# A change to a kernel

A Trainium2 kernel in raw Bass. Each change is traced through the code before it is run; then its result is given, and at the end why.

## The inputs

From the reference program:

~~~python
kernel_name = 'mk_flamingo_gated_d1_seqx_r8_d10e80'
~~~

The reference program's inputs, by name, type and shape:

~~~text
x: float32 [32, 64, 512]
ctx_4096: float32 [32, 64, 512]
g_xattn: float32 [1]
g_ffn: float32 [1]
L0_xattn_Wq: float32 [512, 4096]
L0_xattn_Wk: float32 [512, 1024]
L0_xattn_Wv: float32 [512, 1024]
L0_xattn_Wo: float32 [4096, 512]
L0_xattn_q_norm_w: float32 [128]
L0_xattn_k_norm_w: float32 [128]
L0_ffn_gate_w: float32 [513, 3]
L0_ffn_gate_b: float32 [3]
L0_ffn_w1: float32 [3, 512, 512]
L0_ffn_b1: float32 [3, 512]
L0_ffn_w2: float32 [3, 512, 512]
L0_ffn_b2: float32 [3, 512]
~~~

## The kernel

This version passes the check below. Parts that the changes do not touch are left out, as marked.

~~~python
import concourse.bass as bass
from concourse import mybir
from contextlib import ExitStack
B, S, D = 32, 64, 512
HEADS, KVH, HD = 32, 8, 128
GRP = HEADS // KVH
NE = 3
P = 128
CH = D // P
NB = P // S
CELLS = 4
QUARTERS = B // (NB * CELLS)
ITS = KVH // 2
NIT = QUARTERS * ITS
GATED = (QUARTERS - 1) * ITS
UNITS = 2 * CELLS
NUNIT = NIT * UNITS
# ... lines 18 to 29 left out
SETS = ((0, (QUARTERS - 1) * CELLS), ((QUARTERS - 1) * CELLS, CELLS))
# ... lines 31 to 33 left out
XBUF = 4
ROW_AT, ROWS = {}, 0
# ... lines 36 to 38 left out
def flamingo_block(nc, x, ctx_rows, g_xattn, g_ffn, wq, wk, wv, wo, qnw, knw, gate_w, gate_b, w1, b1, w2, b2, consts, x2_dram, p_dram, q_dram, out):
# ... lines 40 to 52 left out
    with es:
# ... lines 54 to 66 left out
        gw_sb = gw_all.rearrange("p (d e) -> p d e", e=NE)
# ... lines 68 to 115 left out
        hg = sb("hg", [P, n12, NE])
        hgt = sb("hgt", [P, 2, NE])
        gate_stat = sb("gate_stat", [P, 2, 6]), sb("gate_mom", [P, 5, 2]), sb("gate_mean", [P, 2]), sb("gate_vare", [P, 2]), sb("gate_minus", [P, 2])
        gate_mean, gate_vare = gate_stat[2:4]
        gate_rstd = sb("gate_rstd", [P, 2])
        gate_shift = sb("gate_shift", [P, 2])
        gw_sum = sb("gw_sum", [P, NE])
        gwl = sb("gwl", [P, NE])
        gb = sb("gb", [P, NE])
        slot_t = [sb(f"slot_t{k}", [1, 2 * n], i32) for k, n in enumerate(TILES)]
        pick_t = [sb(f"pick_t{k}", [1, 2 * n], i32) for k, n in enumerate(TILES)]
        def scratch(region, n):
# ... lines 128 to 140 left out
            out = {"rt": [take(n) for _ in range(19)], "r3": [take(n, NE) for _ in range(8)], "pick": take(2, n, NE),
                   "both": take(n, NE), "gate": take(n, NE), "own": take(2, n, NE),
# ... lines 143 to 158 left out
        after = sb("after", [P, 3 * 4 * PIECE])
        b2_sb, gw_late, set_two, junk_a, junk_d = (after[:, a:b] for a, b in (
            (0, NE * D), (NE * D, 2 * NE * D), (2 * NE * D, 3 * NE * D), (9 * D, 10 * D), (10 * D, 11 * D)))
        gw_late_v = gw_late.rearrange("p (d e) -> p d e", e=NE)
        homes = [scratch(y_free, SETS[0][1]), scratch(set_two, SETS[1][1])]
        def bank(name, n=1):
            return es.enter_context(nc.psum_tensor("ps_" + name, [P, n * 512], fp32))
        ps_q, ps_kv, ps_tq, ps_s, ps_tp, ps_o, ps_y = (bank(n, 2 if n == "kv" else 1) for n in ("q", "kv", "tq", "s", "tp", "o", "y"))
# ... lines 167 to 170 left out
        q_bank = [ps_kv1 if s in (5, 7) else ps_q[:, :] for s in range(UNITS)]
# ... lines 172 to 182 left out
        y_next, x2_out = sem("y_next"), sem("x2_out")
        q_done, kv_done, tk_done, s_done, o_done, y_done = (sem(n) for n in (
            "q_done", "kv_done", "k_transposed", "scores_done", "o_done", "y_done"))
        q_sq, q_eps, q_pow, q_set, q_turn, q_out, q_in = (sem(n) for n in (
# ... lines 187 to 192 left out
        g_stats, g_mom, g_eps, g_norm, g_pow, g_copy, g_dot, g_abs, w_sum, g_kept, gw_in, gw_in2, f_bias, b1_in, b2_in, s_rows = (sem(n) for n in (
            "gate_stats", "gate_moments", "gate_eps", "gate_rstd", "gate_shift", "gate_row_copied", "gate_dots", "gate_strength", "gate_w_sum", "gate_kept",
# ... lines 195 to 205 left out
        def wait(eng, s, value):
            if not isinstance(value, int) or value > 0:
                eng.wait_ge(s, value)
        def since(it, s, back):
            return not isinstance(it, int) or it * UNITS + s >= back
        def prep_stage(it, q):
            if q == QUARTERS - 1:
                return -UNITS
# ... lines 214 to 218 left out
        def piece_home(t, it, j):
            last = isinstance(it, int) and it == NIT - 1
# ... lines 221 to 225 left out
            if last:
                first = (kvt_hi if t is w_hi else kvt_lo)
# ... lines 228 to 256 left out
        def kvt_cell(t, par, cell):
            if isinstance(cell, int):
                v = t[:, (par * CELLS + cell) * TILE:(par * CELLS + cell + 1) * TILE]
            else:
                v = t[:, bass.ds(par * CELLS * TILE + cell * TILE, TILE)]
            return v.rearrange("p (c n) -> p c n", c=CH)
        def prep_dst(t, par, cell, src):
            v = kvt_cell(t, par, cell)
            if src == 1:
                return v[:, :, S:3 * S]
            return v.rearrange("p c (r s) -> p c r s", r=4)[:, :, 0:4:3, :]
        def as_fp32(a):
            return a.bitcast(fp32)
        def bank_rows(b, src):
            v = b.rearrange("p (c t) -> p c t", c=CH)
            return v if src == 1 else v.rearrange("p c (b s) -> p c b s", b=NB)
        first_bank = ((ps_y, ps_tp, ps_y, ps_y), (ps_tq, ps_s, ps_o, ps_o))
        def set_of(t):
            return (0, t) if t < TILES[0] else (1, t - TILES[0])
        def kind(n):
            return (n + n // 2) % 2
        def expert_of(eng, n):
            k, t = set_of(n // 2)
            eng.wait_ge(tab_set, k + 1)
            at = kind(n) * TILES[k] + t
            return eng.value_load(pick_t[k][0:1, at:at + 1], min_val=kind(n), max_val=kind(n) + 1)
        def iterations(eng, body):
            body(0, 0)
            with eng.Fori(1, ITS) as it:
                body(it, 0)
            for q in range(1, QUARTERS - 1):
                with eng.Fori(q * ITS, (q + 1) * ITS) as it:
                    body(it, q)
            with eng.Fori(GATED, NIT - 2) as it:
                body(it, QUARTERS - 1)
            body(NIT - 2, QUARTERS - 1)
            body(NIT - 1, QUARTERS - 1)
        def gated(it, q):
            if q in (1, 2):
                return ((it - ITS, it - q * ITS),)
            if q == QUARTERS - 1 and not isinstance(it, int):
# ... lines 298 to 304 stand in the diff
        block = es.enter_context(nc.Block())
        @block.sync
        def _(sp):
            def cols(t, c, n, first):
                return t[:, c, first:first + n] if isinstance(first, int) else t[:, c, bass.ds(first, n)]
            def load_piece(it, j):
                n = FIRST + it * TURNS + j
                gp, coming = ((it + k) % ITS if isinstance(it, int) else sp.snap((it + k) % ITS) for k in range(2))
                if not isinstance(it, int) or n >= FIRST + RING:
                    sp.wait_ge(w_lo_set, n - RING + 1 - FIRST_LO)
                else:
                    sp.wait_ge(first_lo if n % 2 else w_lo_set, n % RING // 2 + 1)
                dst = raw[:, j % RING, :]
                last = isinstance(it, int) and it == NIT - 1
                if j < 4:
                    src = cols(wq_v, j, PIECE, gp * (2 * PIECE) + PIECE)
                elif j < 8:
                    src = out_rows(gp * (2 * GRP) + j - 4)
                elif last and j < 12:
                    src = w1_v[:, j - 8, :]
                elif last and j < 16:
                    src = out_rows(gp * (2 * GRP) + GRP + j - 12)
                elif last:
                    src = w1_v[:, CH + j - 16, :] if j < 20 else w2_v[:, j - 20, :]
                elif j < 16:
                    if j < 12:
                        src = cols(wq_v, j - 8, PIECE, coming * (2 * PIECE))
                    else:
                        src = kv_src(j - 12, coming)
                        dst = dst.rearrange("p (c n) -> p c n", c=2)
                else:
                    src = out_rows(gp * (2 * GRP) + GRP + j - 16)
                sp.dma_start(dst, src).then_inc(ld[j % RING], 16)
            def out_rows(r):
# ... lines 339 to 343 left out
            def row(t, cell):
                return t[:, cell, :] if isinstance(cell, int) else t[:, bass.ds(sp.snap(cell), 1), :].rearrange("p a d -> p (a d)")
            def load_x(it):
# ... lines 347 to 349 left out
                sp.dma_start(xrow, row(x_rows, p)).then_inc(xrow_in, 16)
            def load_ctx(it):
                p = it + CELLS
                sp.wait_ge(xn_set, p + 1)
                sp.dma_start(xrow, row(c_rows, p)).then_inc(crow_in, 16)
            def load_y(q):
                sp.wait_ge(x2_out, 16 * (q - 1))
                sp.wait_ge(g_kept, 1 + CELLS * (q - 1))
                sp.dma_start(y[:, q % 2 * CELLS:(q % 2 + 1) * CELLS, :], x_rows[:, q * CELLS:(q + 1) * CELLS, :]).then_inc(y_next, 16)
            def store_y(q):
                sp.wait_ge(y_added, (q + 1) * (UNITS * ITS))
# ... lines 361 to 370 left out
            def put_q(turned, half):
                sp.wait_ge(q_turn, turned)
# ... lines 373 to 379 left out
            def unit_loads(it, s):
                if since(it, s, 1):
                    turned = it * UNITS + s if isinstance(it, int) else sp.snap(it * UNITS + s)
                    get_q(turned, (s + 1) % 2)
                coming = [(it, j) for j in pieces_of(it, s + 1)] if s < UNITS - 1 else [(it + 1, j) for j in pieces_of(it + 1, 0)]
                if isinstance(it, int) and (it == 0 and s == 0 or it == NIT - 1 and s == UNITS - 1):
                    coming = []
                if since(it, s, 2):
                    turned = it * UNITS + s - 1 if isinstance(it, int) else sp.snap(it * UNITS + (s - 1))
# ... lines 389 to 391 left out
                if since(it, s, 2):
                    get_p(turned, s % 2)
                put_q(it * UNITS + s + 1 if isinstance(it, int) else sp.snap(it * UNITS + (s + 1)), s % 2)
                for where, j in coming[1:]:
                    load_piece(where, j)
            def iteration_loads(it, ctx=True, x=True, y_of=None):
                for s in range(UNITS):
                    unit_loads(it, s)
                    if y_of is not None and s == 2:
# ... lines 401 to 413 left out
            def store_tile(t):
                k, at = set_of(t)
                half = P // NB
                for b in range(NB):
                    r = sp.value_load(slot_t[k][0:1, NB * at + b:NB * at + b + 1], min_val=0, max_val=B - 1)
                    sp.wait_ge(t_y, 2 * t + 2)
                    wait(sp, t_out, 16 * (NB * t + b))
# ... lines 421 to 432 left out
            for s in range(UNITS):
                unit_loads(0, s)
                if s == 2:
                    load_x(0)
                    sp.dma_start(y[:, CELLS:2 * CELLS, :], x_rows[:, CELLS:2 * CELLS, :]).then_inc(y_next, 16)
# ... lines 438 to 444 left out
            with sp.Fori(1, ITS) as it:
                iteration_loads(it)
            iteration_loads(ITS)
            store_y(0)
            with sp.Fori(ITS + 1, 2 * ITS) as it:
                iteration_loads(it)
            iteration_loads(2 * ITS, y_of=2)
            store_y(1)
            with sp.Fori(2 * ITS + 1, GATED - 1) as it:
# ... lines 454 to 458 left out
            for s in range(UNITS):
# ... lines 460 to 467 left out
            for s in range(UNITS):
# ... lines 469 to 514 left out
        def _(pool):
# ... lines 516 to 528 left out
            def gate_power(c, n):
                pool.wait_ge(g_eps, c + 1)
                pow_(gate_rstd[:, 0:n], gate_vare[:, 0:n], n).then_inc(g_norm, 1)
                pool.wait_ge(g_norm, c + 1)
                nc.gpsimd.tensor_tensor(gate_shift[:, 0:n], gate_stat[4][:, 0:n], gate_rstd[:, 0:n], ALU.mult).then_inc(g_pow, 1)
            def gate_keep(k, j):
                pool.wait_ge(g_dot, k * NE + NE)
# ... lines 536 to 540 left out
            def iteration(it, q):
                for s in range(UNITS):
                    i = it * UNITS + s
# ... lines 544 to 557 left out
                    cells = gated(it, q)
                    if cells and s == stats_unit(q):
                        gate_power(it - ITS, len(cells))
                    for j, (k, _cell) in enumerate(cells):
# ... lines 562 to 580 left out
        def _(act_e):
# ... lines 582 to 588 left out
            def q_part(i, s):
                act_e.wait_ge(q_done, i + 1)
                wait(act_e, q_out, 16 * i)
                for g in range(GRP):
                    last = nc.scalar.activation(q_blocks[:, g * HD:(g + 1) * HD], q_bank[s][:, g * HD:(g + 1) * HD], ACT.Square,
                                                accum_out=ssq[:, 0, g:g + 1])
                last.then_inc(q_sq, 1)
            def p_high(m):
                act_e.wait_ge(p_in, 64 * (m + 1))
                wait(act_e, o_done, m)
# ... lines 599 to 603 left out
            def kv_part(it, c):
                act_e.wait_ge(kv_done, it * CELLS + c + 1)
                for b in range(NB):
                    for hh in range(2):
                        last = nc.scalar.activation(khat[:, b, hh, :], kv_all[:, 0, b, hh, :], ACT.Square,
                                                    accum_out=ssk[:, 0, b * 2 + hh:b * 2 + hh + 1])
                last.then_inc(k_sq, 1)
                nc.scalar.activation(v_hi[:, c, :, :, :], kv_all[:, 1, :, :, :], ACT.Copy, scale=tanh_x).then_inc(vhi_set, 1)
            def softmax(m):
                act_e.wait_ge(max_set, m + 1)
                wait(act_e, p_turn, m)
                for r in range(GRP):
                    last = nc.scalar.activation(prob[:, r, :], ps_s[:, r * HD:(r + 1) * HD], ACT.Exp,
                                                bias=nmax[:, r:r + 1], accum_out=rsum[:, r:r + 1])
                last.then_inc(exp_set, 1)
            def first_turned(cell, src):
                turned, hi_set = ((ctx_t, ctx_hi), (lat_t, lat_hi))[src]
                act_e.wait_ge(turned, cell + 1)
                nc.scalar.activation(prep_dst(kvt_hi, 0, cell, src), bank_rows(first_bank[src][cell][:, :], src), ACT.Copy).then_inc(hi_set, 1)
            def gate_strength(c, k, j, row):
# ... lines 624 to 626 left out
                nc.scalar.activation(xn, row, ACT.Abs, scale=gate_rstd[:, j:j + 1], bias=gate_shift[:, j:j + 1],
                                     accum_out=asum[:, bass.ds(act_e.snap(k), 1)]).then_inc(g_abs, 1)
            def iteration(it, q):
                start = isinstance(it, int) and it == 0
                for s in range(UNITS):
                    i = it * UNITS + s
                    if since(it, s, 2):
                        softmax(i - 2)
                    q_part(i, s)
                    if since(it, s, 3):
# ... lines 637 to 643 left out
                    for j, (k, cell) in enumerate(gated(it, q)):
                        if s == strength_unit(j):
                            at = act_e.snap(cell + (q - 1) % 2 * CELLS)
                            gate_strength(it - ITS, k, j, y[:, bass.ds(at, 1), :].rearrange("p a d -> p (a d)"))
# ... lines 648 to 654 left out
                    if since(it, s, 3):
# ... lines 656 to 662 left out
            def late_strength(c):
                act_e.wait_ge(l_norm, c + 1)
                wait(act_e, l_abs, c)
                nc.scalar.activation(junk_a, h[:, c, :], ACT.Abs, accum_out=asum[:, c:c + 1]).then_inc(l_abs, 1)
            def h_high(t):
                act_e.wait_ge(t_hturn, t + 1)
                wait(act_e, t_up, 2 * t - 2)
                nc.scalar.activation(hT_hi[t % 2], h_bank, ACT.Copy).then_inc(t_hhi, 1)
            def a_high(n):
                act_e.wait_ge(t_turn, n + 1)
                wait(act_e, t_down, n - 1)
                nc.scalar.activation(aT_hi[n % 2], turn_bank[n % 2], ACT.Copy).then_inc(t_ahi, 1)
            def functions(n):
                t, b = n // 2, n % 2
                act_e.wait_ge(t_b1, n + 1)
                wait(act_e, t_turn, n - 1)
# ... lines 679 to 681 left out
                for dst, f, on in (one[::-1], two[::-1], two, one)[n % 4]:
                    last = nc.scalar.activation(dst, t1[b], f, scale=on)
                last.then_inc(t_act, 1)
            act_e.dma_start(ident, consts[:, 0:P]).then_inc(s_cst, 16)
            act_e.dma_start(y[:, CELLS, :], c_rows[:, 0, :]).then_inc(c_in[0], 16)
            for k, a in enumerate((g_xattn, g_ffn)):
                act_e.dma_start(small[:, k:k + 1], a.partition_broadcast(P)).then_inc(s_par, 16)
            for k, a in enumerate((qnw, knw)):
# ... lines 690 to 741 left out
        def _(dve):
            V = nc.vector
            def moments(n, summed, squared, done, count, homes_=(bnst, mom, mean, vare)):
                bnst, mom, mean, vare = homes_[:4]
                stat = bnst[:, 0:n, :].rearrange("p c (k t) -> p c k t", k=2)
                dve.wait_ge(summed, count + 1)
                V.tensor_tensor(mom[:, 0, 0:n], stat[:, :, 0, 1], stat[:, :, 1, 1], ALU.add)
                V.tensor_tensor(mom[:, 1, 0:n], stat[:, :, 0, 1], stat[:, :, 1, 1], ALU.subtract)
                V.tensor_tensor(mom[:, 2, 0:n], stat[:, :, 0, 2], stat[:, :, 1, 2], ALU.add).then_inc(squared, 1)
                dve.wait_ge(squared, 2 * count + 1)
                V.tensor_scalar(mean[:, 0:n], mom[:, 0, 0:n], 0.5, None, ALU.mult)
                V.tensor_scalar(mom[:, 3, 0:n], mom[:, 2, 0:n], 1.0 / D, LN_EPS, ALU.mult, ALU.add)
                V.tensor_tensor(mom[:, 4, 0:n], mom[:, 1, 0:n], mom[:, 1, 0:n], ALU.mult).then_inc(squared, 1)
                dve.wait_ge(squared, 2 * count + 2)
                if len(homes_) > 4:
                    V.tensor_scalar(homes_[4][:, 0:n], mean[:, 0:n], -1.0, None, ALU.mult)
                V.scalar_tensor_tensor(vare[:, 0:n], mom[:, 4, 0:n], 0.25, mom[:, 3, 0:n], ALU.mult, ALU.add).then_inc(done, 1)
            def ln_stats(p, row):
                V.bn_stats(bnst[:, 0, :], row).then_inc(st_a, 1)
                moments(1, st_a, st_b, st_c, p)
            def ln_apply(p, row, dst):
                dve.wait_ge(ln_pow, p + 1)
                V.tensor_scalar(dst, row, mean[:, 0:1], rstd[:, 0:1], ALU.subtract, ALU.mult).then_inc(xn_set, 1)
# ... lines 765 to 768 left out
            def first_low(cell, src):
                hi_set, lo_set = ((ctx_hi, ctx_lo), (lat_hi, lat_lo))[src]
                dve.wait_ge(hi_set, cell + 1)
                V.tensor_tensor(prep_dst(kvt_lo, 0, cell, src), bank_rows(first_bank[src][cell][:, :], src),
                                as_fp32(prep_dst(kvt_hi, 0, cell, src)), ALU.subtract).then_inc(lo_set, 1)
# ... lines 774 to 788 left out
            def turn_q(i, s):
                dve.wait_ge(q_set, i + 1)
                turn_blocks(q_bank[s], q_blocks).then_inc(q_turn, 1)
# ... lines 792 to 794 left out
            def o_low(m):
                dve.wait_ge(oThi_set, m + 1)
                V.tensor_tensor(oT_lo[:, :, :, :], ps_o[:, :].rearrange("p (b g s) -> p g b s", b=NB, g=GRP),
                                as_fp32(oT_hi[:, :, :, :]), ALU.subtract).then_inc(oTlo_set, 1)
            def k_turned(it, c):
                dve.wait_ge(tk_done, it * CELLS + c + 1)
                V.tensor_scalar(kT[:, c, :, :, :].rearrange("p b h k -> p (b h k)"), ps_kv0, kw, None, ALU.mult).then_inc(kT_set, 1)
            def k_sum_v_low(it, c):
                n = it * CELLS + c + 1
                dve.wait_ge(k_sq, n)
                V.tensor_scalar(ssk[:, 1, :], ssk[:, 0, :], RMS_EPS * HD, None, ALU.add).then_inc(k_eps, 1)
                dve.wait_ge(vhi_set, n)
                V.scalar_tensor_tensor(v_lo[:, c, :, :, :], kv_all[:, 1, :, :, :], tanh_x, as_fp32(v_hi[:, c, :, :, :]),
                                       ALU.mult, ALU.subtract).then_inc(vlo_set, 1)
            def scale_k(it, c):
                dve.wait_ge(k_pow, it * CELLS + c + 1)
                V.tensor_tensor(khat[:, :, :, :], kv_all[:, 0, :, :, :],
                                ssk[:, 2, :].rearrange("p (b h) -> p b h", h=2).unsqueeze(3).to_broadcast([P, NB, 2, HD]),
                                ALU.mult).then_inc(k_set, 1)
            def row_max(m):
                dve.wait_ge(s_done, m + 2)
                V.tensor_reduce(nmax[:, :], ps_s[:, :].rearrange("p (r k) -> p r k", r=GRP), AX.X, ALU.max,
                                negate=True).then_inc(max_set, 1)
            def normalise(m):
                dve.wait_ge(exp_set, m + 1)
                V.reciprocal(rinv[:, :], rsum[:, :]).then_inc(inv_set, 1)
                dve.wait_ge(inv_set, m + 1)
                V.tensor_tensor(prob, prob, rinv[:, :].unsqueeze(2).to_broadcast([P, GRP, HD]), ALU.mult).then_inc(p_set, 1)
            def turn_p(m):
                dve.wait_ge(p_set, m + 1)
                wait(dve, p_out, 16 * m)
                turn_blocks(ps_tp[:, :], p_blocks).then_inc(p_turn, 1)
            def add_y(m, slot):
                dve.wait_ge(y_done, m + 1)
                yt = y[:, slot, :] if isinstance(slot, int) else y[:, bass.ds(slot, 1), :].rearrange("p a d -> p (a d)")
                V.tensor_tensor(yt, ps_y[:, :], yt, ALU.add).then_inc(y_added, 1)
# ... lines 831 to 841 stand in the diff
                    dve.wait_ge(y_added, cell + (q * (UNITS * ITS) - CELLS + 1))
                    if not j:
                        dve.wait_ge(g_kept, k + 1)
                if e or j:
                    dve.wait_ge(g_dot, k * NE + e)
                V.tensor_scalar(ps_tq[:, :], row, 1.0, None, ALU.mult).then_inc(g_copy, 1)
                dve.wait_ge(g_copy, k * NE + (e + 1))
                V.tensor_tensor_reduce(out=ps_tq[:, :], in0=ps_tq[:, :], in1=gw_sb[:, :, e], scale=1.0, scalar=0.0,
                                       op0=ALU.mult, op1=ALU.add, accum_out=hgt[:, j, e:e + 1]).then_inc(g_dot, 1)
            def gate_weights(k):
                dve.wait_ge(gw_in, 16)
                V.tensor_reduce(gw_sum[:, :], gw_sb.rearrange("p d e -> p e d"), AX.X, ALU.add).then_inc(w_sum, 1)
            links = [0]
            def link(ins):
                links[0] += 1
                ins.then_inc(chain, 1)
                dve.wait_ge(chain, links[0])
            def bc(a):
                return a.unsqueeze(2).to_broadcast([P, a.shape[1], NE])
            def be(a, n):
                return a.unsqueeze(1).to_broadcast([P, n, NE])
            def router_sums(k):
                G, n = homes[k], SETS[k][1]
                dve.wait_ge(r_sum, k + 1)
                dve.wait_ge(x2_out, 48)
                V.tensor_scalar(G["rt"][0], sum_bank[k][:, 0:n], 1.0 / ((S - VIS) * D), None, ALU.mult)
                V.tensor_scalar(G["rt"][1], sum_bank[k][:, n:2 * n], 1.0 / (VIS * D), 1e-8, ALU.mult, ALU.add).then_inc(r_taken, 1)
            def router_logits(k):
                G, n = homes[k], SETS[k][1]
                rt, r3 = G["rt"], G["r3"]
                dve.wait_ge(r_taken, 2 * k + 1)
                dve.wait_ge(f_bias, 32)
                if k:
                    dve.wait_ge(l_dot, CELLS * NE)
# ... lines 876 to 891 left out
            def router_scores(k):
                G = homes[k]
# ... lines 894 to 898 left out
            def router_top(k):
                G = homes[k]
                rt, r3, pick = G["rt"], G["r3"], G["pick"]
                score, rank = r3[5], r3[6]
                s0, s1, s2 = (score[:, :, e] for e in range(NE))
# ... lines 904 to 913 left out
                V.tensor_scalar(G["both"], rank, 2.0, None, ALU.not_equal)
                link(V.tensor_scalar(pick[:, 1, :, :], rank, 1.0, None, ALU.is_equal))
                V.tensor_reduce(rt[12], score, AX.X, ALU.max).then_inc(r_top, 1)
            def router_gates(k):
                G = homes[k]
# ... lines 919 to 927 left out
            def picked(k):
# ... lines 929 to 931 left out
                V.tensor_copy(G["own"], b[:, 0:2 * n * NE].rearrange("p (k c e) -> p k c e", k=2, c=n))
                at = [2 * n * NE + half * n * NE for half in range(2)]
                for half in range(2):
                    all_ = b[0:32, at[half]:at[half] + n * NE].rearrange("p (c e) -> p c e", e=NE)
                    last = V.tensor_copy(G["eq"][:, half, 0:n], all_[:, :, 0])
                    last = V.tensor_copy(G["eq"][:, half, n:2 * n], all_[:, :, 2])
                last.then_inc(r_taken, 1)
# ... lines 939 to 970 left out
                link(V.tensor_reduce(G["rank"], square, AX.X, ALU.add))
            def sort_slots(k):
                G, n, m = homes[k], SETS[k][1], 2 * SETS[k][1]
                link(V.tensor_tensor(G["eq"], across(G["cls"], 2), along(row_of("classes"), m), ALU.is_equal))
                link(V.tensor_reduce(G["count"], G["eq"], AX.X, ALU.add))
                link(V.tensor_tensor(G["odds"], along(G["count"], n), across(row_of("odds")[:, 0:n], 2), ALU.is_equal))
                link(V.tensor_reduce(G["odd"], G["odds"], AX.X, ALU.add))
                V.scalar_tensor_tensor(G["pad0"], G["cls"], 0.0, G["odd"][:, 0:1].to_broadcast([32, m]), ALU.is_ge, ALU.mult)
                V.scalar_tensor_tensor(G["pay"], G["cls"], 32.0, row_of(f"batch{k}"), ALU.mult, ALU.add)
                link(V.scalar_tensor_tensor(G["pad1"], G["cls"], 1.0, G["odd"][:, 1:2].to_broadcast([32, m]), ALU.is_ge, ALU.mult))
                link(V.tensor_tensor(G["slot"], G["rank"], G["pad0"], ALU.add))
                link(V.tensor_tensor(G["slot"], G["slot"], G["pad1"], ALU.add))
            def sort_place(k):
                G, n, m, slots = homes[k], SETS[k][1], 2 * SETS[k][1], 2 * TILES[k]
                link(V.tensor_tensor(G["square"], across(G["slot"], slots), along(row_of("slots")[:, 0:slots], m), ALU.is_equal))
                link(V.tensor_tensor(G["square"], G["square"], across(G["pay"], slots), ALU.mult))
                link(V.tensor_reduce(G["row0"][:, 1:], G["square"], AX.X, ALU.add))
            def sort_tables(k):
                G, slots, tiles = homes[k], 2 * TILES[k], TILES[k]
                for a, b in (("row0", "row1"), ("row1", "row2")):
                    old, new = G[a], G[b]
                    link(V.scalar_tensor_tensor(G["gap"][:, 1:], old[:, 2:], 0.0, old[:, 1:slots], ALU.is_equal, ALU.mult))
                    V.tensor_copy(new[:, 1:2], old[:, 1:2])
                    link(V.tensor_tensor(new[:, 2:], old[:, 2:], G["gap"][:, 1:], ALU.add))
                v = G["row2"][:, 1:]
                link(V.tensor_scalar(G["one"], v, 32.5, None, ALU.is_gt))
                link(V.scalar_tensor_tensor(G["two"], v, 64.5, G["one"], ALU.is_gt, ALU.add))
                link(V.scalar_tensor_tensor(G["gap"], G["two"], -32.0, v, ALU.mult, ALU.add))
                first = lambda a: a[0:1, :]
                by_tile = first(G["two"]).rearrange("p (t b) -> p t b", b=NB)[:, :, 0]
                V.tensor_scalar(slot_t[k][:, :], first(G["gap"]), -1.0, None, ALU.add)
                V.tensor_scalar(pick_t[k][:, 0:tiles], by_tile, 0.0, None, ALU.is_equal)
                V.tensor_scalar(pick_t[k][:, tiles:2 * tiles], by_tile, 1.5, 1.0, ALU.is_lt, ALU.add).then_inc(tab_set, 1)
            chain_steps = {(NIT - 2, 0): (gate_weights,), (NIT - 2, 1): (router_sums,), (NIT - 2, 2): (router_logits,), (NIT - 2, 3): (router_scores, router_top), (NIT - 2, 4): (picked,),
# ... lines 1005 to 1017 stand in the diff
                p, gp = it + CELLS, (it % ITS if isinstance(it, int) else dve.snap(it - q * ITS))
                if isinstance(it, int):
                    before = (it * UNITS - CELLS + 2 * UNITS * ITS) // (UNITS * ITS) % 2 * CELLS
                elif q == 0:
                    before = 0
                else:
                    before = dve.snap((it * UNITS - CELLS) // (UNITS * ITS) % 2 * CELLS)
                for s in range(UNITS):
# ... lines 1026 to 1031 stand in the diff
                        dve.wait_ge(xrow_in, it * 16 + 16)
                        ln_stats(p, xrow)
                    if s == prep + 1:
# ... lines 1035 to 1041 stand in the diff
                    if 1 <= s <= CELLS:
                        k_turned(it, s - 1)
                    sum_q(i)
                    if since(it, s, 3):
                        p_low(i - 3)
                    if start and s in (1, 2):
                        first_low(s + 1, 0)
                    scale_q(i, s)
# ... lines 1050 to 1059 stand in the diff
                    for step in chain_steps.get((it, s), ()) if isinstance(it, int) else ():
                        if step not in behind_k:
                            step(0)
                    if s == prep + 3:
                        par = (q + 1) % 2
# ... lines 1065 to 1077 stand in the diff
                        if step in behind_k:
                            step(0)
                    if start and s == 0:
                        first_low(1, 0)
# ... lines 1082 to 1090 stand in the diff
                wait(dve, t_hturn, t - 1)
                rows = xt[t % XBUF]
                V.tensor_scalar(hx[t % 2], rows[:, 0:D], rows[:, MEAN:MEAN + 1], rows[:, RSTD:RSTD + 1],
                                ALU.subtract, ALU.mult).then_inc(t_hx, 1)
            def first_piece_low(n):
                dve.wait_ge(w_hi_set, n + 1)
                V.tensor_tensor(first_home(w_lo, n), first_raw(n), as_fp32(first_home(w_hi, n)), ALU.subtract).then_inc(first_lo, 1)
            first_ln(0)
            first_piece_low(1)
            first_low(0, 1)
            first_piece_low(3)
            first_low(0, 0)
            first_piece_low(5)
            first_piece_low(7)
            dve.wait_ge(s_par, 64)
            V.tensor_tensor(small[:, 7:8], small[:, 4:5], small[:, 5:6], ALU.mult).then_inc(s_prod, 1)
            dve.wait_ge(s_prod, 1)
            V.tensor_scalar(kw, small[:, 7:8], float(HD) ** 0.5, None, ALU.mult).then_inc(s_kw, 1)
            dve.wait_ge(s_kw, 1)
            first_ln(1)
            first_low(1, 1)
            dve.wait_ge(s_tanh, 1)
            iterations(dve, iteration)
            halves = [y[:, par * CELLS:(par + 1) * CELLS, :] for par in range(2)]
            def h_low(t):
                dve.wait_ge(t_hhi, t + 1)
                V.tensor_tensor(hT_lo[t % 2], h_bank, as_fp32(hT_hi[t % 2]), ALU.subtract).then_inc(t_hlo, 1)
            def a_low(n):
                dve.wait_ge(t_ahi, n + 1)
                V.tensor_tensor(aT_lo[n % 2], turn_bank[n % 2], as_fp32(aT_hi[n % 2]), ALU.subtract).then_inc(t_alo, 1)
            chosen = {}
            def add_b1(n):
                chosen[n] = expert_of(dve, n)
                dve.wait_ge(t_up, n + 1)
                wait(dve, t_act, n - 1)
                V.tensor_tensor(t1[n % 2], up_bank[n % 2], b1_sb[:, bass.ds(chosen[n] * D, D)], ALU.add).then_inc(t_b1, 1)
            def add_functions(n):
                dve.wait_ge(t_act, n + 1)
                V.tensor_tensor(f_one[n % 2], f_one[n % 2], f_two[n % 2], ALU.add).then_inc(t_sum, 1)
            def gate_col(n):
                k = GB if kind(n) else GA
                return xt[n // 2 % XBUF][:, k:k + 1]
            def add_b2(n):
                rows = xt[n // 2 % XBUF][:, 0:D]
                dve.wait_ge(t_hx, n // 2 + 1)
                wait(dve, t_b2, n if n % 2 else 0)
                V.scalar_tensor_tensor(rows, b2_sb[:, bass.ds(chosen.pop(n) * D, D)], gate_col(n), rows, ALU.mult, ALU.add).then_inc(t_b2, 1)
            def add_expert(n):
                rows = xt[n // 2 % XBUF][:, 0:D]
                dve.wait_ge(t_down, n + 1)
# ... lines 1141 to 1150 stand in the diff
            add_b1(0)
            dve.wait_ge(q_out, 16 * N)
            h_rows(1)
            o_low(N - 3)
            row_max(N - 1)
            p_low(N - 2)
            normalise(N - 1)
            turn_p(N - 1)
            add_y(N - 3, CELLS + 1)
            o_low(N - 2)
            h_low(1)
            add_functions(0)
            dve.wait_ge(p_out, 16 * N)
            add_b1(1)
            add_y(N - 2, CELLS + 2)
            a_low(0)
            add_functions(1)
            p_low(N - 1)
            add_b1(2)
            h_rows(2)
            o_low(N - 1)
            a_low(1)
            dve.wait_ge(b2_in, 16)
            add_b2(0)
            add_b2(1)
            add_functions(2)
            def late_stats(k):
                dve.wait_ge(y_added, NUNIT)
                for c in range(CELLS):
                    last = V.bn_stats(bnst[:, c, :], y_last[:, c, :])
                last.then_inc(l_stats, 1)
                moments(CELLS, l_stats, l_mom, l_eps, 0)
            def late_apply(k):
                dve.wait_ge(l_pow, 1)
# ... lines 1185 to 1191 left out
            def late_dots(c):
                def dots(k):
                    dve.wait_ge(gw_in2, 16)
                    dve.wait_ge(l_norm, c + 1)
                    for e in range(NE):
                        wait(dve, l_dot, c * NE + e)
# ... lines 1198 to 1205 left out
            for n in range(2, STEPS + 2):
# ... lines 1207 to 1218 left out
                if n == 2:
                    add_y(N - 1, CELLS + 3)
                if 2 < n < STEPS:
                    add_functions(n)
                for part_of in later.get(n, ()):
                    part_of(1)
        @block.tensor
        def _(pe):
            mm = nc.tensor.matmul
            def split_product(out, pairs, each=None):
                n = len(pairs)
                for k, (a_hi_, a_lo_, b_hi_, b_lo_) in enumerate(pairs):
                    if each is not None:
# ... lines 1232 to 1234 left out
                    last = mm(out, a_lo_, b_hi_, start=False, stop=k == n - 1)
                return last
            def turn_into(bank, rows, done):
                for c in range(CH):
                    last = nc.tensor.transpose(bank[:, c * P:(c + 1) * P], rows[:, c * P:(c + 1) * P], ident)
                last.then_inc(done, 1)
# ... lines 1241 to 1246 left out
            def turn_k(it, c):
                pe.wait_ge(vlo_set, it * CELLS + c + 1)
                pe.wait_ge(k_set, it * CELLS + c + 1)
                for k in range(2 * NB):
                    last = nc.tensor.transpose(ps_kv0[:, k * P:(k + 1) * P], khat[:, k // 2, k % 2, :], ident)
                last.then_inc(tk_done, 1)
            def project_kv(b, par, c_):
                hi, lo = kvt_cell(kvt_hi, par, c_), kvt_cell(kvt_lo, par, c_)
                rows = lambda t, c: t[:, c, b * 2 * S:(b + 1) * 2 * S]
                return split_product(ps_kv1 if b else ps_kv0, [
                    (rows(hi, c), rows(lo, c), w_slot(w_hi, KV + c), w_slot(w_lo, KV + c)) for c in range(CH)])
            def weigh_v(m, s):
                pe.wait_ge(pTlo_set, m + 2)
                wait(pe, oTlo_set, m)
                c, hh = s % CELLS, s // CELLS
                for b in range(NB):
                    last = split_product(ps_o[:, b * GRP * S:(b + 1) * GRP * S], [
                        (v_hi[:, c, b, hh, :], v_lo[:, c, b, hh, :], pT_hi[:, b, :], pT_lo[:, b, :])])
                last.then_inc(o_done, 1)
            def scores(m, s):
                pe.wait_ge(q_in, 64 * (m + 1))
                wait(pe, exp_set, m)
                c, hh = s % CELLS, s // CELLS
                for r in range(GRP):
                    last = mm(ps_s[:, r * HD:(r + 1) * HD], qT[:, r * P:(r + 1) * P], kT[:, c, r // 2, hh, :], start=True, stop=True)
                last.then_inc(s_done, 1)
            def project_o(m, s):
                pe.wait_ge(oTlo_set, m + 1)
                wait(pe, y_added, m)
                flat = lambda t, h: t[:, h, :, :].rearrange("p b s -> p (b s)")
                w = O0 if s < CELLS else O1
                split_product(ps_y[:, :], [(flat(oT_hi, h), flat(oT_lo, h), w_slot(w_hi, w + h), w_slot(w_lo, w + h))
                                           for h in range(GRP)]).then_inc(y_done, 1)
            def first_chunk(c):
                pe.wait_ge(first_lo if c % 2 else w_lo_set, c // 2 + 1)
            def turn_rows(it, i, s, q):
                p = it + CELLS
                if s == prep_stage(it, q) + 2:
# ... lines 1285 to 1295 stand in the diff
                pe.wait_ge(s_masks, 16)
                pe.wait_ge(l_abs if k else g_abs, n)
                mm(sum_bank[k][:, 0:n], m_text, asum[:, 0:n], start=True, stop=True)
                mm(sum_bank[k][:, n:2 * n], m_vis, asum[:, 0:n], start=True, stop=True).then_inc(r_sum, 1)
            def picks(k):
                n = SETS[k][1]
                pe.wait_ge(r_top, k + 1)
                pick, both = homes[k]["pick"], homes[k]["both"].rearrange("p c e -> p (c e)")
                mm(sum_bank[k][:, 0:2 * n * NE], m_first, pick.rearrange("p k c e -> p (k c e)"), start=True, stop=True)
                for b in range(NB):
                    at = 2 * n * NE + b * n * NE
                    last = mm(sum_bank[k][0:32, at:at + n * NE], m_first[:, b * S:b * S + 32], both, start=True, stop=True)
                last.then_inc(r_pick, 1)
            def iteration(it, q):
                start, last_but_one = (isinstance(it, int) and it == k for k in (0, NIT - 2))
                par, prep, p = q % 2, prep_stage(it, q), it + CELLS
                for s in range(UNITS):
                    i = it * UNITS + s
                    if s == 0:
                        if not start:
                            pe.wait_ge(w_lo_set, it * TURNS - FIRST_LO)
                            pe.wait_ge(lat_lo, (q + 1) * CELLS)
                            pe.wait_ge(ctx_lo, p if q < QUARTERS - 1 else NIT)
                    if s == CELLS:
                        pe.wait_ge(w_lo_set, it * TURNS + 12 - FIRST_LO)
                    if start and s < CELLS:
                        pe.wait_ge(lat_lo, s + 1)
                    if s == 5:
                        pe.wait_ge(vlo_set, it * CELLS + CELLS)
                        pe.wait_ge(k_set, it * CELLS + CELLS)
                    elif 1 <= s <= CELLS:
                        pe.wait_ge(q_turn, i)
                    elif since(it, s, 2):
                        pe.wait_ge(q_turn, i - 1)
# ... lines 1330 to 1333 left out
                    if start and s in (1, 2):
                        pe.wait_ge(c_in[s + 1], 16)
                        wait(pe, ctx_lo, s if s == 2 else 1)
# ... lines 1337 to 1339 left out
                    if s < CELLS:
                        if s == 0:
# ... lines 1342 to 1344 left out
                            if not start:
                                pe.wait_ge(q_turn, i)
# ... lines 1347 to 1349 left out
                        wait(pe, kT_set, it * CELLS + s)
# ... lines 1351 to 1362 left out
                    if last_but_one and s == 1:
                        pe.wait_ge(ctx_lo, NIT)
                        pe.wait_ge(g_dot, n12 * NE)
                        strength_sums(0)
                    if since(it, s, 4):
# ... lines 1368 to 1371 left out
                        project_o(i - 4, (s - 4) % UNITS)
                    if last_but_one and s == CELLS:
                        picks(0)
                    if since(it, s, 3):
                        weigh_v(i - 3, (s - 3) % UNITS)
                    if start:
                        turn_rows(it, i, s, q)
                    if since(it, s, 1):
                        if 1 <= s <= CELLS:
                            pe.wait_ge(kT_set, it * CELLS + s)
                        scores(i - 1, (s - 1) % UNITS)
# ... lines 1383 to 1389 left out
            def up(n):
                chosen[n] = expert_of(pe, n)
                pe.wait_ge(t_hlo, n // 2 + 1)
                wait(pe, t_b1, n - 1)
# ... lines 1394 to 1399 left out
            def turn_h(t):
                pe.wait_ge(t_hx, t + 1)
                wait(pe, t_hlo, t)
                turn_into(h_bank, hx[t % 2], t_hturn)
            def turn_act(n):
                pe.wait_ge(t_sum, n + 1)
                wait(pe, t_alo, n - 1)
                turn_into(turn_bank[n % 2], f_one[n % 2], t_turn)
            def down(n):
                pe.wait_ge(t_alo, n + 1)
                wait(pe, t_y, n - 1)
# ... lines 1411 to 1418 left out
            pe.wait_ge(q_turn, N - 1)
# ... lines 1420 to 1425 left out
            pe.wait_ge(q_turn, N)
# ... lines 1427 to 1458 left out
def kernel(**inputs):
# ... lines 1460 to 1465 left out
    rows = {"ids": np.arange(24), "slots": np.arange(26), "odds": np.arange(1, 24, 2), "classes": np.array([-1, 0])}
    for k, (first, cells) in enumerate(SETS):
        rows[f"batch{k}"] = 33 + np.concatenate([NB * (first + np.arange(cells)) + b for b in range(NB)])
    rows = np.concatenate([rows[name] for name in ROW_AT])
    consts = np.concatenate([np.eye(P), same & late, same & ~late, same & (n[:, None] % S == 0),
                             np.broadcast_to(rows, (P, ROWS))], axis=1).astype(np.float32)
# ... lines 1472 to 1486 left out
~~~

## The check

Each version is built for the chip and then run in the instruction-level simulator with its race detector on. The run must end, and the outputs must be finite and agree with the reference within bounds. A version can fail by a data race, a semaphore race, a deadlock, NaN or inf, wrong values, a read of memory that it has not written, or a refusal by the build. The simulator fills memory that was never written with NaN and refuses most reads of bytes that still belong to an earlier tile. The race detector takes semaphore waits and drains, with what follows from them, as order. Queue order serves between TensorE's matmuls and transposes, except in the row-tile case below; on another engine it does not order a compute instruction's write after an earlier compute instruction's read, whatever the distance. It also counts as data races, when nothing orders them, two engines on one PSUM bank and 32-partition quadrant, reads included; two matmuls from different row tiles of one tiling mode into one bank and quadrant; and two Pool instructions in which different Q7 cores both read or both write the same 16 partitions, the cores being counted from each operand's start partition. A wait on an engine's compute instruction covers its earlier compute instructions. Most reads of SBUF or PSUM bytes last written under another tensor's name are refused, padding included.

## Change 1, to the kernel above

~~~diff
--- before.py
+++ after.py
@@ -298,7 +298,7 @@
                 return tuple((it * 2 - (2 * GATED - 2 * CELLS) + j, it * 2 - 2 * GATED + j) for j in range(2))
             return ()
         def stats_unit(q):
-            return 2 if q < QUARTERS - 1 else 3
+            return 1 if q < QUARTERS - 1 else 3
         def strength_unit(j):
             return CELLS + j
         N = NUNIT
@@ -831,11 +831,10 @@
             def gate_row(q, cell):
                 at = dve.snap(cell + (q - 1) % 2 * CELLS)
                 return y[:, bass.ds(at, 1), :].rearrange("p a d -> p (a d)")
-            def gate_stats(c, rows):
-                for j, row in enumerate(rows):
-                    last = V.bn_stats(gate_stat[0][:, j, :], row)
-                last.then_inc(g_stats, 1)
-                moments(len(rows), g_stats, g_mom, g_eps, c, gate_stat)
+            def gate_row_stats(q, j, row):
+                ins = V.bn_stats(gate_stat[0][:, j, :], row)
+                if q < QUARTERS - 1 or j:
+                    ins.then_inc(g_stats, 1)
             def gate_dot(q, k, j, e, row, cell):
                 if e == 0:
                     dve.wait_ge(gw_in, 16)
@@ -1005,13 +1004,18 @@
                            (NIT - 1, 0): (router_gates, row_stats), (NIT - 1, 1): (sort_rank,), (NIT - 1, 2): (sort_slots,),
                            (NIT - 1, 3): (sort_place, sort_tables)}
             behind_k = (router_scores, router_top)
-            one_cell = {(1, False): ((0, 0),), (2, True): ((0, 1),), (3, True): ((0, 2),)}
-            two_cells = {(1, True): ((0, 0),), (1, False): ((0, 1),), (2, True): ((0, 2),), (2, False): ((1, 0), (1, 1)), (3, True): ((1, 2),)}
-            def gate_dots(it, q, s, early):
+            one_cell = {1: ((0, 0), (0, None)), 2: ((0, 1),), 3: ((0, 2),)}
+            two_cells = {1: ((0, 0), (0, 1), (0, None)), 2: ((0, 2), (1, 0), (1, None)), 3: ((1, 1), (1, 2))}
+            def gate_parts(it, q, s):
                 cells = gated(it, q)
-                for j, e in (one_cell if len(cells) == 1 else two_cells).get((s, early), ()) if cells else ():
+                for j, e in (one_cell if len(cells) == 1 else two_cells).get(s, ()) if cells else ():
                     k, cell = cells[j]
-                    gate_dot(q, k, j, e, gate_row(q, cell), cell)
+                    if e is None:
+                        gate_row_stats(q, j, gate_row(q, cell))
+                    else:
+                        gate_dot(q, k, j, e, gate_row(q, cell), cell)
+                if cells and s == stats_unit(q):
+                    moments(len(cells), g_stats, g_mom, g_eps, it - ITS, gate_stat)
             def iteration(it, q):
                 start, final = (isinstance(it, int) and it == k for k in (0, NIT - 1))
                 prep = prep_stage(it, q)
@@ -1026,6 +1030,15 @@
                     i = it * UNITS + s
                     if since(it, s, 2):
                         row_max(i - 2)
+                    if since(it, s, 5):
+                        if s < 5:
+                            add_y(i - 5, before + (s + 3) % CELLS)
+                        else:
+                            if s == 5:
+                                wait(dve, y_next, q * 16)
+                            add_y(i - 5, q % 2 * CELLS + s - 5)
+                    if since(it, s, 4):
+                        o_low(i - 4)
                     if start and s == 1:
                         first_ln(3)
                     if s == prep:
@@ -1035,7 +1048,6 @@
                         if q:
                             dve.wait_ge(g_kept, it + (1 - ITS))
                         ln_apply(p, xrow, xn)
-                    gate_dots(it, q, s, True)
                     if since(it, s, 2):
                         normalise(i - 2)
                         turn_p(i - 2)
@@ -1050,10 +1062,7 @@
                     turn_q(i, s)
                     if start and s == 0:
                         first_ln(2)
-                    gate_dots(it, q, s, False)
-                    cells = gated(it, q)
-                    if cells and s == stats_unit(q):
-                        gate_stats(it - ITS, [gate_row(q, cell) for _k, cell in cells])
+                    gate_parts(it, q, s)
                     if s == prep + 2:
                         par = (q + 1) % 2
                         rows_turned(p, prep_dst(kvt_hi, par, gp, 1), prep_dst(kvt_lo, par, gp, 1), 1)
@@ -1065,13 +1074,6 @@
                         rows_turned(p, prep_dst(kvt_hi, par, gp, 0), prep_dst(kvt_lo, par, gp, 0), 0)
                     if s < CELLS:
                         k_sum_v_low(it, s)
-                    if since(it, s, CELLS):
-                        if s < CELLS:
-                            add_y(i - CELLS, before + s)
-                        else:
-                            if s == CELLS:
-                                wait(dve, y_next, q * 16)
-                            add_y(i - CELLS, q % 2 * CELLS + s - CELLS)
                     if s < CELLS:
                         scale_k(it, s)
                     for step in chain_steps.get((it, s), ()) if isinstance(it, int) else ():
@@ -1082,9 +1084,7 @@
                         first_low(2, 1)
                     if start and s == 1:
                         first_low(3, 1)
-                    if since(it, s, 3):
-                        o_low(i - 3)
-                    if final and s == UNITS - 2:
+                    if final and s == UNITS - 1:
                         h_rows(0)
             def h_rows(t):
                 dve.wait_ge(xt_in[t % XBUF], 32 * (t // XBUF + 1))
@@ -1141,10 +1141,12 @@
                 dve.wait_ge(t_b2, n // 2 * 2 + 2)
                 wait(dve, t_y, n if n % 2 else 0)
                 V.scalar_tensor_tensor(rows, down_bank[n % 2], gate_col(n), rows, ALU.mult, ALU.add).then_inc(t_y, 1)
+            o_low(N - 4)
             row_max(N - 2)
             h_low(0)
             normalise(N - 2)
             turn_p(N - 2)
+            add_y(N - 5, CELLS + 3)
             p_low(N - 3)
             add_y(N - 4, CELLS + 0)
             dve.wait_ge(b1_in, 16)
@@ -1285,11 +1287,13 @@
                     pe.wait_ge(xn_set, p + 1)
                     pe.wait_ge(ctx_lo, p)
                     if q:
-                        pe.wait_ge(q_turn, i + 1)
+                        pe.wait_ge(g_dot, it * NE + (2 - ITS * NE))
                     turn_into(ps_tq, xn, lat_t)
                 if s == prep_stage(it, q) + 3:
                     pe.wait_ge(crow_in, it * 16 + 16)
                     pe.wait_ge(lat_lo, p + 1)
+                    if q:
+                        pe.wait_ge(g_dot, it * NE + (3 - ITS * NE))
                     turn_into(ps_tq, xrow, ctx_t)
             def strength_sums(k):
                 n = SETS[k][1]
~~~

### Trace

1. Inventory, in diff order.
 - `stats_unit`: 2 becomes 1 for q<3; shared by DVE and Pool.
 - `gate_stats` becomes `gate_row_stats`: `gate_stat[0]`, `g_stats`.
 - Dot tables re-dealt; `gate_parts` replaces `gate_dots`: `ps_tq`, `g_copy`, `g_dot`, `hgt`, moments.
 - Unit head: `add_y(i-5)` and `o_low(i-4)` replace the later `add_y(i-4)` and `o_low(i-3)`: `y`, `ps_y`, `ps_o`, `oT_lo`.
 - Early dots removed; `gate_parts` follows `turn_q`.
 - `h_rows(0)` moves from unit 6 to unit 7 of the last trip.
 - Tail gains `o_low(N-4)` and `add_y(N-5, CELLS+3)`.
 - PE `turn_rows`: `q_turn` wait replaced by `g_dot` 3k+2; a new `g_dot` 3k+3 wait.

2. Constants: CELLS=4, QUARTERS=4, ITS=4, NIT=16, UNITS=8, N=128, GATED=12. Gates run at it 4..11 (k=it-4, one cell) and at it 12, 13 (k=8,9 and 10,11).

3. Slots of `add_y(i-5)`. At s=0, m%8=3 and `(s+3)%CELLS`=3. At s=4, m%8=7, cell 3. At s=5, m%8=0, slot `q%2*CELLS+0`. For s<5, m lies in the previous iteration, whose half is `before`. At it=4, `before`=(32-4)//32%2*4=0, quarter 0, correct. First trip: `since(it,s,5)` gives `add_y(0)` at i=5, slot 0. Last trip: i=127 adds 122, slot 4+2. The tail adds 123 (123%8=3) at `CELLS+3`, then 124 at `CELLS+0`. No unit is skipped. The `y_next` wait moves to s=5 with the quarter's first add.

4. Does the pipeline cycle? In PE unit i, `project_o(i-4)` waits y_added i-4 and oTlo_set i-3. DVE supplies both at the head of unit i, `add_y(i-5)` and `o_low(i-4)`. Those need `project_o(i-5)` and `weigh_v(i-4)`, PE unit i-1. `row_max(i-2)`, before them, needs `scores(i-2)`, also PE unit i-1. Its `s_done, m + 2` looks one too high; read literally, it would need scores(m+1), which waits exp_set m+1. That would already deadlock the passing kernel, so an initial increment must stand in omitted lines; the `pTlo_set` count has the same offset. No cycle.

5. Which order did the removed wait on `y_done` carry? `v_lo[:, c]` at unit i=8it+c was last read by `weigh_v(i-4)`; `o_low(i-4)` now waits `oThi_set` at this unit's head, the same place in the queue as the old end of unit i-1. `kT[:, c]` is last read by scores(i-5), covered by `row_max`. `khat` is covered by `tk_done` in `k_turned`. Accumulation into one slot, m then m+4, is ordered because `y_done` m+1 follows `project_o`, which waited y_added m.

6. Is the gated row complete? it=4, cell 0 asks y_added 0+32-4+1=29. `add_y(28)` now runs at i=33, the head of unit 1; the dot comes later in unit 1. At it=12, cell 1 asks 94: `add_y(93)` is at i=98, head of unit 2; `(1,0)` sits in unit 2. Cell 0 asks 93, supplied by `add_y(92)` at i=97. Each `(j,None)` follows its `(j,0)`, so the stats reads stand behind the same wait.

7. Stats counts: q 1 and 2 increment `g_stats` once a trip. q=3 increments only at j=1, whose completion covers the j=0 stats. `moments` waits c+1 with c=it-4; totals agree through c=9. Overwriting `gate_vare` and `gate_minus` while Pool reads them? `if not j: dve.wait_ge(g_kept, k + 1)` precedes the stats. At k=8 it needs 9; if this excluded an initial count, Pool would need the very dots it blocks. The passing code therefore has one earlier increment, and the count means keep(k-1). It follows `gate_power` on Pool; the old `gate_stat[0]` reads are closed by the `squared` wait.

8. Dot sequence in q=3: 00,01 | 02,10 | 11,12. For (1,0) at k=9, `g_dot` waits 27, the total after k=8. `g_copy` counts k*3+e+1 stay in step. j=1 stats finish in unit 2 and moments run in unit 3, where Pool's `gate_power` also stands.

9. Pool at unit 1 waits `g_eps`, set after `turn_q`. Would Pool hold back q power? At old unit 2 the same relation existed, so its q work must precede the gate block. The keep loop also follows that block. The layer-norm power placement is in omitted lines; it could matter if it stood after `gate_power` in unit 1.

10. `ps_tq`, against PE. `prep_stage` for q 1 and 2 is omitted. With prep 0, lat turns in unit 2 after g_dot 3k+2 (e1, unit 2); `rows_turned` waits for it. Dot e2 is in unit 3 and ctx turns after g_dot 3k+3. The limits `it*NE + (2 - ITS*NE)` equal 3k+2: 2 at it=4, 23 at it=11. With prep 1, e2 could meet the lat turn; the two thresholds match prep 0, but no printed line states it. For e2's overwrite of `ps_tq` after DVE's own lat reads, queue order is insufficient. The later `k_eps` to Pool to `k_pow` wait in `scale_k` supplies order. At q=3, prep=-8, so PE makes no turn.

11. Does the ctx wait cycle? DVE e2 needs turn_q of unit 3, hence the unit's q projection. The old lat wait, `q_turn, i + 1`, shows that the turn site stands after that projection. `strength_sums` asks 36 dots at it=14; k 0..11 give 36.

12. Tail: `o_low(N-4)` keeps its queue place. `add_y(N-5)` now follows `h_low(0)`. `h_low(0)` needs PE `turn_h(0)` and ACT `h_high(0)`, while `project_o(N-4)` needs `add_y(N-5)`. If PE or ACT placed the latter dependency first, a cycle would form. The PE tail has a wait for `q_turn, N - 1`, one short of all q turns, but whether `turn_h(0)` goes first is in omitted lines. `h_rows(0)` at unit 7 is safe if PE's h turn is after q(N-1). No printed line forms the cycle.

13. Operands: DVE reads and writes of `y`, PSUM fp32 banks and SBUF stats are the former instructions; no allocation changes.

14. Weighing: counts, slots and buffer orders close on printed lines. The remaining risks are a tail deadlock and the prep stage against `ps_tq`, both in omitted lines. The riskiest access is e2's copy into `ps_tq` between two PE turns, closed by DVE's wait for the lat turn and PE's `g_dot` 3k+3 wait. The forecast is a pass.

Verdict before the run: it passes the check (chance of passing: 76 in 100).

### Result

The version passed the check. It also gave the right result on a Trainium2 chip.

## Why change 1 passed

A near version failed with a data race:

~~~text
PsumBankConflict: PSUM bank conflict (core 0): PE WRITE(ps_tq) and the earlier DVE WRITE(ps_tq) both use PSUM bank 3, partitions 0-31, and nothing orders them: the earlier instruction is DVE instruction #526 and engine PE is only synchronized with DVE instructions through #525.
[cut]
~~~

From that version to this one:

~~~diff
--- before.py
+++ after.py
@@ -1288,9 +1288,11 @@
                     pe.wait_ge(ctx_lo, p)
                     if q:
-                        pe.wait_ge(q_turn, i + 1)
+                        pe.wait_ge(g_dot, it * NE + (2 - ITS * NE))
                     turn_into(ps_tq, xn, lat_t)
                 if s == prep_stage(it, q) + 3:
                     pe.wait_ge(crow_in, it * 16 + 16)
                     pe.wait_ge(lat_lo, p + 1)
+                    if q:
+                        pe.wait_ge(g_dot, it * NE + (3 - ITS * NE))
                     turn_into(ps_tq, xrow, ctx_t)
             def strength_sums(k):
~~~

The easiest place to break was `ps_tq`, shared by the DVE gate dots and PE's row turns. The dots now run in `gate_parts`, after `turn_q(i, s)`. A wait for `q_turn, i + 1` therefore covers DVE only through that turn and misses the copy behind it.

The near version kept that wait for the lat turn and had none on `g_dot` for the ctx turn. Its message says PE is synchronized only through DVE #525, while DVE #526 writes `ps_tq`. Likely #526 is `V.tensor_scalar(ps_tq[:, :], row, ...)` directly behind a `turn_q`, with PE's write in `turn_into(ps_tq, xn, lat_t)`; the message does not name the call.

This version waits for `g_dot` 3k+2 (2 at it=4, 23 at it=11) before the lat turn and 3k+3 before the ctx turn. Each count is reached only when the copy and dot before it have completed.

The deciding rule is in the stated check and in the Trainium skill's PSUM page: two engines on one bank and quadrant need ordering. The skill says the chip raises an error for overlapping accesses. The near version on a chip: not run.

The trace in hindsight. The forecast was right. Step 10 decided it: it recounted the two `g_dot` thresholds and set them against the dots in units 2 and 3; step 11 showed that they close no cycle. Step 5 is loose in one phrase: `o_low(i-4)` is not in the same place in the queue as at the old end of unit i-1, because `row_max(i-2)` now stands before it; it still precedes the write of `v_lo`. Step 4 (`s_done`), step 7 (an earlier `g_kept` increment), step 9 (Pool's power order), step 10 (prep 0) and step 12 (PE's tail order) rested on left-out lines or inference. The passing run settles that these give no deadlock and no reported race; it does not show the omitted lines themselves. The trace did not spell out that `q_turn, i + 1` no longer covers dots moved behind `turn_q`, though its unit 2 account contains the fact.

To carry over. When work on a shared PSUM bank is moved behind the instruction whose semaphore another engine waits on, check that what this engine waits for still covers the moved work, at each of its later reads and writes of the bank.
